# A change to a kernel

A Trainium2 kernel in raw Bass. Each change is traced through the code before it is run; then its result is given, and at the end why.

## The inputs

The reference program's inputs, by name, type and shape:

~~~text
x: float32 [64, 32, 128]
ctx_2048: float32 [64, 257, 256]
L0_xattn_w_qkv: float32 [384, 128]
L0_xattn_w_proj: float32 [128, 128]
L0_xattn_b_proj: float32 [128]
L0_attn_time_maa_x: float32 [1, 1, 128]
L0_attn_time_maa_w: float32 [1, 1, 128]
L0_attn_time_maa_k: float32 [1, 1, 128]
L0_attn_time_maa_v: float32 [1, 1, 128]
L0_attn_time_maa_r: float32 [1, 1, 128]
L0_attn_time_maa_g: float32 [1, 1, 128]
L0_attn_time_maa_w1: float32 [128, 160]
L0_attn_time_maa_w2: float32 [5, 32, 128]
L0_attn_time_decay: float32 [1, 1, 128]
L0_attn_time_decay_w1: float32 [128, 64]
L0_attn_time_decay_w2: float32 [64, 128]
L0_attn_time_faaaa: float32 [16, 8]
L0_attn_W_r: float32 [128, 128]
L0_attn_W_k: float32 [128, 128]
L0_attn_W_v: float32 [128, 128]
L0_attn_W_g: float32 [128, 128]
L0_attn_W_o: float32 [128, 128]
L0_attn_ln_w: float32 [128]
L0_attn_ln_b: float32 [128]
L0_ffn_gate_w: float32 [128, 8]
L0_ffn_Wg: float32 [8, 128, 352]
L0_ffn_Wu: float32 [8, 128, 352]
L0_ffn_Wd: float32 [8, 352, 128]
L0_ffn_Sg: float32 [128, 176]
L0_ffn_Su: float32 [128, 176]
L0_ffn_Sd: float32 [176, 128]
~~~

## The kernel

This version passes the check below. Parts that the changes do not touch are left out, as marked.

~~~python
from contextlib import ExitStack
import concourse.bass as bass
from concourse import mybir
F32 = mybir.dt.float32
F32R = mybir.dt.float32r
ALU = mybir.AluOpType
ACT = mybir.ActivationFunctionType
AX = mybir.AxisListType
P = 128
C = 128
B = 64
N = 32
NT = B * N // P
BLK = 512
NB = B * N // BLK
TPB = BLK // P
SPB = BLK // N
H = 16
D = C // H
G = 4
HG = H // G
NCTX = 257
KC = 2
KEYS = NCTX + N
LN_EPS = 1e-5
GN_EPS = 1e-5 * 64
TM = 32
TD = 64
# ... lines 29 to 34 stand in the diff
TIME_W_DMAS = 20
FFN_W_DMAS = 10
def expert_chunks(width):
    n = -(-width // P)
    size = -(-width // (16 * n)) * 16
    return [(s, min(size, width - s)) for s in range(0, width, size)]
def perceiver_layer(nc, t, out):
# ... lines 42 to 44 left out
    with ExitStack() as whole:
        def sem(name):
            return whole.enter_context(nc.semaphore(name))
        def sb(name, shape, scope=whole):
            return scope.enter_context(nc.sbuf_tensor(name, shape, F32))
        psum = whole.enter_context(nc.psum_tensor("psum", [P, 8, BLK], F32))
        bank = [psum[:, i, :] for i in range(8)]
        x_res = sb("x_res", [P, NT, C])
        x_cen = sb("x_cen", [P, NT, C])
        x_sq = sb("x_sq", [P, NT, C])
        ln_T = sb("ln_T", [P, B * N])
        ln_sum = sb("ln_sum", [P, NT])
        ln_negmean = sb("ln_negmean", [P, NT])
        ln_sqsum = sb("ln_sqsum", [P, NT])
        ln_var = sb("ln_var", [P, NT])
        ln_rstd = sb("ln_rstd", [P, NT])
        minus_half = sb("minus_half", [P, NT])
        ones = sb("ones", [P, G])
        ident = sb("ident", [P, P])
# ... lines 64 to 70 left out
        decay_w1 = sb("decay_w1", [P, TD])
        decay_w2 = sb("decay_w2", [TD, C])
        w_time = sb("w_time", [P, 5, C])
        param_rows = sb("param_rows", [NPAR, C])
# ... lines 75 to 81 stand in the diff
        s_time_w_in = sem("s_time_w_in")
        s_ffn_w_in = sem("s_ffn_w_in")
        s_x_in = [sem(f"s_x_in{i}") for i in range(NB)]
# ... lines 85 to 89 left out
        s_ln_var = sem("s_ln_var")
        s_ln_rstd = sem("s_ln_rstd")
        s_ln_norm = sem("s_ln_norm")
        s_ln_turned = sem("s_ln_turned")
        s_ln_T = sem("s_ln_T")
        s_const = sem("s_const")
        def ln_vector(v, which, x_ready=None):
            at = NB * which
            def centre(n):
                tiles = slice(TPB * n, TPB * n + TPB)
# ... lines 100 to 108 left out
            def variance(n):
                tiles = slice(TPB * n, TPB * n + TPB)
# ... lines 111 to 129 left out
        def ln_scalar_square(act, which, blocks):
            for n in blocks:
                tiles = slice(TPB * n, TPB * n + TPB)
                act.wait_ge(s_ln_cen, NB * which + n + 1)
                nc.scalar.activation(x_sq[:, tiles, :], x_cen[:, tiles, :], ACT.Square).then_inc(s_ln_sq, 1)
# ... lines 135 to 138 left out
        def ln_gpsimd(pool, which):
            for n in range(NB):
                tiles = slice(TPB * n, TPB * n + TPB)
                pool.wait_ge(s_ln_var, NB * which + n + 1)
                nc.gpsimd.tensor_tensor(ln_rstd[:, tiles], ln_var[:, tiles], minus_half[:, tiles],
                                        ALU.pow).then_inc(s_ln_rstd, 1)
        def ln_tensor(pe, which, banks):
            for n in range(NB):
                pe.wait_ge(s_ln_norm, NB * which + n + 1)
                if n >= 2:
                    pe.wait_ge(s_ln_T, NB * which + n - 1)
                for k in range(TPB):
                    last = pe.transpose(bank[banks[n % 2]][:, P * k:P * k + P], x_cen[:, TPB * n + k, :], ident[:])
                last.then_inc(s_ln_turned, 1)
        with ExitStack() as scope:
# ... lines 154 to 213 left out
            S_BANK = [(0, 1), (2, 3)]
            PT_BANK = [4, 5]
            KEY_BANK = bank[6]
# ... lines 217 to 234 left out
            def _(sp):
# ... lines 236 to 253 left out
                sp.dma_start(mix_w2[:], mix_w2_rows[0:4 * TM, :]).then_inc(s_time_w_in, 16)
                sp.dma_start(mix_w2_last[:], mix_w2_rows[4 * TM:5 * TM, :]).then_inc(s_time_w_in, 16)
                sp.dma_start(decay_w1[:], t["L0_attn_time_decay_w1"]).then_inc(s_time_w_in, 16)
                sp.dma_start(decay_w2[:], t["L0_attn_time_decay_w2"]).then_inc(s_time_w_in, 16)
                for k, name in enumerate(["W_r", "W_k", "W_v", "W_g", "W_o"]):
                    sp.dma_start(w_time[:, k, :], t["L0_attn_" + name]).then_inc(s_time_w_in, 16)
                for k, name in enumerate(["time_maa_x", "time_maa_w", "time_maa_k", "time_maa_v", "time_maa_r",
                                          "time_maa_g", "time_decay"]):
                    sp.dma_start(param_rows[k:k + 1, :], t["L0_attn_" + name].rearrange("a b c -> (a b) c")).then_inc(s_time_w_in, 16)
                sp.dma_start(param_rows[PAR_BONUS:PAR_BONUS + 1, :],
                             t["L0_attn_time_faaaa"].rearrange("(a h) d -> a (h d)", a=1)).then_inc(s_time_w_in, 16)
                for k, name in ((PAR_LN_W, "ln_w"), (PAR_LN_B, "ln_b")):
                    sp.dma_start(param_rows[k:k + 1, :], t["L0_attn_" + name].rearrange("(a c) -> a c", a=1)).then_inc(s_time_w_in, 16)
                def expert_weights(turn):
                    if turn == 1:
                        sp.dma_start(w_gate[:], t["L0_ffn_Wg"].rearrange("e h i -> h e i")).then_inc(s_ffn_w_in, 16)
                    elif turn == 2:
# ... lines 271 to 277 stand in the diff
                        sp.dma_start(ws_gate[:], t["L0_ffn_Sg"]).then_inc(s_ffn_w_in, 16)
                        sp.dma_start(ws_up[:], t["L0_ffn_Su"]).then_inc(s_ffn_w_in, 16)
                        for k, (start, size) in enumerate(expert_chunks(IS)):
                            sp.dma_start(ws_down[0:size, k, :], t["L0_ffn_Sd"][start:start + size, :]).then_inc(s_ffn_w_in, 16)
# ... lines 282 to 286 left out
                with sp.Fori(TURNS_WITH_WEIGHTS + 1, B // NSLOT) as turn:
# ... lines 288 to 290 left out
            def _(pool):
# ... lines 292 to 302 left out
                g.affine_select(out=ident[:], in_=ident[:], compare_op=ALU.not_equal, fill=1.0, base=0,
                                pattern=[[-1, P]], channel_multiplier=1)
                g.affine_select(out=head_of[:], in_=head_of[:], compare_op=ALU.is_ge, fill=0.0, base=0,
                                pattern=[[-D, H]], channel_multiplier=1)
                link(g.affine_select(out=quad_of[:], in_=quad_of[:], compare_op=ALU.is_ge, fill=0.0, base=0,
                                     pattern=[[-N, G]], channel_multiplier=1))
                g.affine_select(out=head_of[:], in_=head_of[:], compare_op=ALU.is_ge, fill=0.0, base=D - 1,
                                pattern=[[D, H]], channel_multiplier=-1)
# ... lines 311 to 355 left out
                def step(b, u):
                    if not first(b, 1):
                        pack_own(b - 1, (u + 1) % 2)
                    if not (isinstance(b, int) and b == B - 1):
                        ready_q(b + 1, (u + 1) % 2)
                    ready_v(b, u, u % 2)
                    if not first(b, 1):
                        spread(b - 1, (u + 1) % 2)
# ... lines 364 to 403 left out
                def step(b, u):
                    par = u % 2
                    keys_out(b, (u + 1) % 2, (u + 1) % 2, not first(b, 1),
                             not (isinstance(b, int) and b == B - 1))
                    for h in range(2):
                        act.wait_ge(s_max, 2 * b + (h + 1))
                        if h == 0 and not first(b, 2):
                            act.wait_ge(s_pT, 2 * b - 2)
                            act.wait_ge(s_probs_own, b - 1)
                            act.wait_ge(s_inv, b - 1)
                        for k in range(2):
                            gr = 2 * h + k
                            last = nc.scalar.activation(probs[:, par, gr, :], bank[S_BANK[h][k]][:, 0:KEYS], ACT.Exp,
                                                        bias=neg_max[:, par, gr:gr + 1],
                                                        accum_out=row_sum[:, par, gr:gr + 1])
                        last.then_inc(s_exp, 1)
# ... lines 420 to 585 left out
        w_split = {(name, part): whole.enter_context(nc.sbuf_tensor(f"{name}_{part}", shape, F32R))
                   for name, shape in (("gate", [P, E, I]), ("up", [P, E, I]), ("shared_gate", [P, IS]), ("shared_up", [P, IS]))
                   for part in ("high", "low")}
        s_w_high = sem("s_w_high")
        s_w_low = sem("s_w_low")
        def weight_parts(name, e):
            routed, shared = {"gate": (w_gate, ws_gate), "up": (w_up, ws_up)}[name]
            if e < E:
                return routed[:, e, :], w_split[name, "high"][:, e, :], w_split[name, "low"][:, e, :]
            return shared[:], w_split["shared_" + name, "high"][:], w_split["shared_" + name, "low"][:]
        splits = [(name, e) for e in range(E + 1) for name in ("gate", "up")]
        with ExitStack() as scope:
            def tile(name, shape):
                return sb(name, shape, scope)
# ... lines 600 to 613 left out
            key = tile("key", [P, 2, BLK])
            value = tile("value", [P, BLK])
            gate = tile("gate", [P, 2, BLK])
# ... lines 617 to 620 left out
            read = tile("read", [P, LAG + 1, BLK])
# ... lines 622 to 638 left out
            PROD, Y, POST = (4, 5), bank[6], bank[7]
# ... lines 640 to 871 left out
            def _(v):
                ln_vector(v, 1)
                v.wait_ge(s_params, 1)
                for s in order:
# ... lines 876 to 933 left out
                    elif s[0] == "mean":
# ... lines 935 to 939 left out
                        nc.vector.tensor_tensor(y_cen[:], y_sum[:], POST, ALU.subtract).then_inc(s_y_cen, 1)
                    elif s[0] in ("inverse0", "inverse1"):
                        half = int(s[0][-1])
                        part = slice(BLK // 2 * half, BLK // 2 * (half + 1))
# ... lines 944 to 946 left out
                        nc.vector.reciprocal(y_rstd[:, part], y_std[:, part]).then_inc(s_y_rstd, 1)
                    elif s[0] == "norm":
# ... lines 949 to 951 left out
                        nc.vector.tensor_tensor(y_norm[:], y_cen[:], y_rstd[:], ALU.mult).then_inc(s_y_norm, 1)
                    elif s[0] == "output":
                        v.wait_ge(s_out, n + 1)
# ... lines 955 to 1096 stand in the diff
                done = [0]
                def step(ins):
                    done[0] += 1
                    ins.then_inc(s_top, 1)
                    v.wait_ge(s_top, done[0])
# ... lines 1102 to 1156 stand in the diff
        'L0_attn_time_decay', 'L0_attn_time_decay_w1', 'L0_attn_time_decay_w2', 'L0_attn_time_faaaa',
        'L0_attn_W_r', 'L0_attn_W_k', 'L0_attn_W_v', 'L0_attn_W_g', 'L0_attn_W_o',
        'L0_attn_ln_w', 'L0_attn_ln_b', 'L0_ffn_gate_w', 'L0_ffn_Wg', 'L0_ffn_Wu', 'L0_ffn_Wd',
        'L0_ffn_Sg', 'L0_ffn_Su', 'L0_ffn_Sd']
def kernel(**inputs):
# ... lines 1162 to 1167 left out
    for name in _INS:
        a = _np.ascontiguousarray(inputs[name])
        arrays[f"in_{name}"] = a
        handles[name] = nc.dram_tensor(f"in_{name}", a.shape, _mybir.dt.from_np(a.dtype), kind="ExternalInput").ap()
    out = nc.dram_tensor("out_0", (B, N, C), F32, kind="ExternalOutput").ap()
# ... lines 1173 to 1175 left out
~~~

## The check

Each version is built for the chip and then run in the instruction-level simulator with its race detector on. The run must end, and the outputs must be finite and agree with the reference within bounds. A version can fail by a data race, a semaphore race, a deadlock, NaN or inf, wrong values, a read of memory that it has not written, or a refusal by the build. The simulator fills memory that was never written with NaN and refuses most reads of bytes that still belong to an earlier tile.

## Change 1, to the kernel above

~~~diff
--- before.py
+++ after.py
@@ -29,6 +29,11 @@
 E = 8
 I = 352
 IS = 176
+TOP = 2
+TOKENS = B * N
+SLOTS = P
+NTILE = (TOP * TOKENS + E * (SLOTS - 1)) // SLOTS
+DROW = 384
 PAR_X, PAR_W, PAR_K, PAR_V, PAR_R, PAR_G, PAR_DECAY, PAR_BONUS, PAR_LN_W, PAR_LN_B = range(10)
 NPAR = 10
 W_R, W_K, W_V, W_G, W_O = range(5)
@@ -75,7 +80,7 @@
         gate_w = sb("gate_w", [P, E])
         w_gate = sb("w_gate", [P, E, I])
         w_up = sb("w_up", [P, E, I])
-        w_down = sb("w_down", [P, E, len(expert_chunks(I)), C])
+        w_down = sb("w_down", [P, E * DROW])
         ws_gate = sb("ws_gate", [P, IS])
         ws_up = sb("ws_up", [P, IS])
         ws_down = sb("ws_down", [P, len(expert_chunks(IS)), C])
@@ -271,7 +276,7 @@
                         sp.dma_start(w_up[:], t["L0_ffn_Wu"].rearrange("e h i -> h e i")).then_inc(s_ffn_w_in, 16)
                     elif turn == 3:
                         for k, (start, size) in enumerate(expert_chunks(I)):
-                            sp.dma_start(w_down[0:size, :, k, :],
+                            sp.dma_start(w_down[:].rearrange("p (e k c) -> p e k c", e=E, c=C)[0:size, :, k, :],
                                          t["L0_ffn_Wd"][:, start:start + size, :].rearrange("e i c -> i e c")).then_inc(s_ffn_w_in, 16)
                     else:
                         sp.dma_start(gate_w[:], t["L0_ffn_gate_w"]).then_inc(s_ffn_w_in, 16)
@@ -955,142 +960,398 @@
                         tiles = slice(TPB * n, TPB * n + TPB)
                         nc.vector.tensor_tensor(x_res[:, tiles, :], x_res[:, tiles, :],
                                                 POST.rearrange("p (t c) -> p t c", c=C), ALU.add).then_inc(s_x2, 1)
+        w_flat = {key: w[:].rearrange("p e i -> p (e i)") for key, w in w_split.items() if key[0] in ("gate", "up")}
+        x_rows = nc.dram_tensor("x_rows", (TOKENS, C), F32, kind="Internal").ap()
+        y_rows = nc.dram_tensor("y_rows", (1 + TOP * TOKENS + NTILE * SLOTS, C), F32, kind="Internal").ap()
+        x_rows_tiles = x_rows.rearrange("(t p) c -> p t c", p=P)
+        y_rows_tiles = y_rows[1:1 + TOP * TOKENS, :].rearrange("(m t p) c -> p m t c", p=P, m=TOP)
         with ExitStack() as scope:
-            def tile(name, shape):
-                return sb(name, shape, scope)
-            logits = tile("logits", [P, NT, E])
+            def tile(name, shape, dtype=F32):
+                return scope.enter_context(nc.sbuf_tensor(name, shape, dtype))
+            NTK = TOP * NT
+            CHUNK = 8
+            NCHUNK = NTK // CHUNK
+            NXS = 8
+            NYS = 4
+            LEAD = 7
+            GROUP = 8
+            PIECES = expert_chunks(IS)
+            NPIECE = len(PIECES) * NB
+            DOWN = expert_chunks(I)
             rank = tile("rank", [P, E])
+            segment = tile("segment", [P, E, NT])
+            ahead = tile("ahead", [P, P])
+            all_ones = tile("all_ones", [P, P])
+            row_no = tile("row_no", [P, P])
+            tile_no = tile("tile_no", [P, NTILE])
+            tile_no_e = tile("tile_no_e", [1, NTILE, E])
+            token_no = tile("token_no", [P, NTK])
+            spare_row = tile("spare_row", [P, NTILE])
             best = tile("best", [P, NT])
             is_best = tile("is_best", [P, NT, E])
             best_rank = tile("best_rank", [P, NT])
-            first_hot = tile("first_hot", [P, NT, E])
+            hot = tile("hot", [P, TOP, NT, E])
             others = tile("others", [P, NT, E])
             second = tile("second", [P, NT])
             is_second = tile("is_second", [P, NT, E])
             second_rank = tile("second_rank", [P, NT])
-            second_hot = tile("second_hot", [P, NT, E])
             gap = tile("gap", [P, NT])
             gap_exp = tile("gap_exp", [P, NT])
             gap_den = tile("gap_den", [P, NT])
-            prob_first = tile("prob_first", [P, NT])
-            prob_second = tile("prob_second", [P, NT])
-            share_first = tile("share_first", [P, NT, E])
-            share_second = tile("share_second", [P, NT, E])
-            combine = tile("combine", [P, NT, E])
-            silu = tile("silu", [P, 2, BLK])
-            hidden = tile("hidden", [P, 2, len(expert_chunks(I)), BLK])
-            x_high = scope.enter_context(nc.sbuf_tensor("x_high", [P, B * N], F32R))
-            x_low = scope.enter_context(nc.sbuf_tensor("x_low", [P, B * N], F32R))
+            prob = tile("prob", [P, TOP, NT])
+            reach = tile("reach", [P, E, NT])
+            padded = tile("padded", [P, E], mybir.dt.int32)
+            tiles_of = tile("tiles_of", [P, E], mybir.dt.int32)
+            tiles_end = tile("tiles_end", [P, E])
+            base = tile("base", [P, E])
+            place = tile("place", [P, NT, E])
+            chosen = tile("chosen", [P, TOP, NT, E])
+            slot_no = tile("slot_no", [P, NTK], mybir.dt.int32)
+            slot_tile = tile("slot_tile", [P, NTK], mybir.dt.int32)
+            slot_row = tile("slot_row", [P, NTK], mybir.dt.int32)
+            tile_past = tile("tile_past", [1, NTILE, E])
+            tile_expert = tile("tile_expert", [1, NTILE])
+            tile_owner = tile("tile_owner", [1, 40], mybir.dt.int32)
+            row_hot = tile("row_hot", [P, NTK, P])
+            tile_hot, tile_token = [w_gate[:].rearrange("p e i -> p (e i)")[:, NTK * NTILE * k:NTK * NTILE * (k + 1)]
+                                    .rearrange("p (k t) -> p k t", t=NTILE) for k in range(2)]
+            is_spare = tile("is_spare", [P, NTILE])
+            spare_dest = tile("spare_dest", [P, NTILE])
+            token_int = tile("token_int", [P, NTILE], mybir.dt.int32)
+            source_row = tile("source_row", [P, NTILE], mybir.dt.int32)
+            dest_row = tile("dest_row", [P, NTILE], mybir.dt.uint32)
+            x_high = tile("x_high", [P, TOKENS], F32R)
+            x_low = tile("x_low", [P, TOKENS], F32R)
+            sh_silu = tile("sh_silu", [P, 2, BLK])
+            sh_up = tile("sh_up", [P, 2, BLK])
+            sh_hidden = tile("sh_hidden", [P, 2, len(PIECES), BLK])
+            sh_out = tile("sh_out", [P, 2, BLK])
+            xs = tile("xs", [P, NXS, C])
+            xs_high = tile("xs_high", [P, 2, P], F32R)
+            xs_low = tile("xs_low", [P, 2, P], F32R)
+            ex_silu = tile("ex_silu", [P, 2, I])
+            ex_hidden = tile("ex_hidden", [P, 2, I])
+            ex_hidden_T = tile("ex_hidden_T", [P, 2, len(DOWN) * P])
+            ys = tile("ys", [P, NYS, C])
+            y_in = row_hot[:].rearrange("p (n m t) c -> p n m t c", n=NB, m=TOP)
+            s_consts = sem("s_consts")
+            s_rows_out = sem("s_rows_out")
             s_x_high = sem("s_x_high")
             s_x_low = sem("s_x_low")
             s_logits = sem("s_logits")
-            s_logits_out = sem("s_logits_out")
-            s_rank = sem("s_rank")
             s_top = sem("s_top")
             s_gap_exp = sem("s_gap_exp")
-            s_up = sem("s_up")
-            s_silu = sem("s_silu")
-            s_hidden_done = sem("s_hidden_done")
-            s_down = sem("s_down")
-            s_acc = sem("s_acc")
+            s_counts = sem("s_counts")
+            s_one_hot = sem("s_one_hot")
+            s_tile_token = sem("s_tile_token")
+            s_inverse = sem("s_inverse")
+            s_sh_gate = sem("s_sh_gate")
+            s_sh_up = sem("s_sh_up")
+            s_sh_silu = sem("s_sh_silu")
+            s_sh_up_out = sem("s_sh_up_out")
+            s_sh_hidden = sem("s_sh_hidden")
+            s_sh_down = sem("s_sh_down")
+            s_sh_out = sem("s_sh_out")
+            s_sh_added = sem("s_sh_added")
+            s_xs = [sem(f"s_xs{i}") for i in range(NXS)]
+            s_ys = [sem(f"s_ys{i}") for i in range(NYS)]
+            s_xs_turned = sem("s_xs_turned")
+            s_xs_high = sem("s_xs_high")
+            s_xs_low = sem("s_xs_low")
+            s_ex_gate = sem("s_ex_gate")
+            s_ex_up = sem("s_ex_up")
+            s_ex_silu = sem("s_ex_silu")
+            s_ex_hidden = sem("s_ex_hidden")
+            s_ex_turned = sem("s_ex_turned")
+            s_ex_hidden_T = sem("s_ex_hidden_T")
+            s_ex_down = sem("s_ex_down")
+            s_ex_out = sem("s_ex_out")
+            s_y_in = [sem(f"s_y_in{n}") for n in range(NB)]
+            s_y_first = sem("s_y_first")
+            s_final = sem("s_final")
             s_stored = sem("s_stored")
-            GATE_BANK, UP_BANK, DOWN_BANK = (0, 1), (2, 3), (4, 5)
-            experts = [(e, expert_chunks(I)) for e in range(E)] + [(E, expert_chunks(IS))]
-            NEX = len(experts)
-            pieces = [(e, k, start, size) for e, chunks in experts for k, (start, size) in enumerate(chunks)]
-            NPIECE = len(pieces)
-            assert NPIECE % 2 == 0
-            last_piece = {e: q for q, (e, _, _, _) in enumerate(pieces)}
-            TOP_GAP = 9
-            def over_blocks(eng, body):
-                body(0)
-                with eng.Fori(1, NB) as n:
-                    body(n)
-            def later(n, q):
-                return q >= 2 or not isinstance(n, int)
+            LN_BANK = (6, 7)
+            SH_GATE, SH_UP, SH_DOWN = (0, 1), (2, 3), (4, 5)
+            LOGITS = bank[6][:, 0:NT * E].rearrange("p (t e) -> p t e", e=E)
+            BEFORE = bank[7][:, 0:NT * E].rearrange("p (t e) -> p t e", e=E)
+            TOTAL = bank[7][:, NT * E:2 * NT * E]
+            INVERSE = bank[6][:, 0:NTILE]
+            XT_BANK, G_BANK, U_BANK, HT_BANK, Y_BANK = (0, 1), (2, 3), (4, 5), bank[6], bank[7]
+            TOP_SECOND_HOT, TOP_GAP, TOP_PLACED, TOP_COLS, TOP_ROWS, TOP_PROB = 11, 12, 22, 25, 30, 33
             block = scope.enter_context(nc.Block())
             @block.sync
             def _(sp):
                 for n in range(NB):
-                    sp.wait_ge(s_acc, NEX * (n + 1))
                     tiles = slice(TPB * n, TPB * n + TPB)
+                    sp.wait_ge(s_ln_norm, NB * 2 + n + 1)
+                    sp.dma_start(x_rows_tiles[:, tiles, :], x_cen[:, tiles, :]).then_inc(s_rows_out, 16)
+                for i in range(NYS):
+                    sp.wait_ge(s_ys[i], 16 * len(range(i, NTILE, NYS)))
+                for n in range(NB):
+                    tiles = slice(TPB * n, TPB * n + TPB)
+                    sp.dma_start(y_in[:, n, 0], y_rows_tiles[:, 0, tiles, :]).then_inc(s_y_in[n], 16)
+                    sp.dma_start(y_in[:, n, 1], y_rows_tiles[:, 1, tiles, :]).then_inc(s_y_in[n], 16)
+                for n in range(NB):
+                    tiles = slice(TPB * n, TPB * n + TPB)
+                    sp.wait_ge(s_final, n + 1)
                     sp.dma_start(out_tiles[:, tiles, :], x_res[:, tiles, :]).then_inc(s_stored, 16)
                 sp.wait_ge(s_stored, 16 * NB)
             @block.gpsimd
             def _(pool):
-                for e in range(E):
-                    last = nc.gpsimd.memset(rank[:, e:e + 1], float(E - e))
-                last.then_inc(s_rank, 1)
-                ln_gpsimd(pool, 2)
-                for n in range(NB):
+                g = nc.gpsimd
+                def rstd(n):
+                    tiles = slice(TPB * n, TPB * n + TPB)
+                    pool.wait_ge(s_ln_var, NB * 2 + n + 1)
+                    g.tensor_tensor(ln_rstd[:, tiles], ln_var[:, tiles], minus_half[:, tiles], ALU.pow).then_inc(s_ln_rstd, 1)
+                def low_part(n):
                     cols = slice(BLK * n, BLK * n + BLK)
                     pool.wait_ge(s_ln_T, 2 * NB + n + 1)
                     pool.wait_ge(s_x_high, n + 1)
-                    nc.gpsimd.tensor_tensor(x_low[:, cols], ln_T[:, cols], x_high[:, cols].bitcast(F32),
-                                            ALU.subtract).then_inc(s_x_low, 1)
+                    g.tensor_tensor(x_low[:, cols], ln_T[:, cols], x_high[:, cols].bitcast(F32), ALU.subtract).then_inc(s_x_low, 1)
+                def shared_hidden(n):
+                    if n >= 2:
+                        pool.wait_ge(s_sh_down, n - 1)
+                    for k, (start, size) in enumerate(PIECES):
+                        q = len(PIECES) * n + k
+                        pool.wait_ge(s_sh_silu, q + 1)
+                        pool.wait_ge(s_sh_up_out, q + 1)
+                        g.tensor_tensor(sh_hidden[0:size, n % 2, k, :], sh_silu[0:size, q % 2, :], sh_up[0:size, q % 2, :],
+                                        ALU.mult).then_inc(s_sh_hidden, 1)
+                def shared_add(n):
+                    tiles = slice(TPB * n, TPB * n + TPB)
+                    pool.wait_ge(s_sh_out, n + 1)
+                    g.tensor_tensor(x_res[:, tiles, :], x_res[:, tiles, :],
+                                    sh_out[:, n % 2, :].rearrange("p (t c) -> p t c", c=C), ALU.add).then_inc(s_sh_added, 1)
+                for e in range(E):
+                    g.memset(rank[:, e:e + 1], float(E - e))
+                g.memset(segment[:], 1.0)
+                g.memset(all_ones[:], 1.0)
+                g.memset(ahead[:], -1.0)
+                g.iota(row_no[:], [[1, P]], 0, 0, allow_small_or_imprecise_dtypes=True)
+                g.iota(tile_no[:], [[1, NTILE]], 0, 0, allow_small_or_imprecise_dtypes=True)
+                g.iota(tile_no_e[:], [[1, NTILE], [0, E]], 0, 0, allow_small_or_imprecise_dtypes=True)
+                g.iota(token_no[:], [[P, NTK]], 1, 1, allow_small_or_imprecise_dtypes=True)
+                g.iota(spare_row[:], [[SLOTS, NTILE]], 1 + TOP * TOKENS, 1, allow_small_or_imprecise_dtypes=True).then_inc(s_consts, 1)
+                pool.wait_ge(s_consts, 1)
+                g.memset(segment[:, :, 0:1], 0.0)
+                g.affine_select(out=ahead[:], in_=ahead[:], compare_op=ALU.is_ge, fill=0.0, base=0,
+                                pattern=[[-1, P]], channel_multiplier=1).then_inc(s_consts, 1)
+                rstd(0)
+                rstd(1)
+                low_part(0)
+                rstd(2)
+                low_part(1)
+                rstd(3)
+                low_part(2)
+                shared_hidden(0)
+                low_part(3)
+                for n in range(1, NB):
+                    shared_hidden(n)
+                def gather(i):
+                    slot = i % NXS
+                    if i >= NXS:
+                        pool.wait_ge(s_xs_turned, i - NXS + 1)
+                    g.indirect_dma_start(xs[:, slot, :], None, x_rows,
+                                         bass.IndirectOffsetOnAxis(ap=source_row[:, i:i + 1].bitcast(mybir.dt.uint32), axis=0)).then_inc(s_xs[slot], 16)
+                def scatter(i):
+                    slot = i % NYS
+                    pool.wait_ge(s_ex_out, i + 1)
+                    g.indirect_dma_start(y_rows, bass.IndirectOffsetOnAxis(ap=dest_row[:, i:i + 1], axis=0),
+                                         ys[:, slot, :], None).then_inc(s_ys[slot], 16)
+                pool.wait_ge(s_rows_out, 16 * NB)
+                pool.wait_ge(s_top, TOP_ROWS)
+                for i in range(NTILE + LEAD):
+                    if i < NTILE:
+                        gather(i)
+                    if 0 < i <= NB:
+                        shared_add(i - 1)
+                    if i >= LEAD:
+                        scatter(i - LEAD)
             @block.scalar
             def _(act):
-                ln_scalar_square(act, 2, range(NB - 1))
-                for n in range(NB):
-                    if n == 1:
-                        ln_scalar_square(act, 2, [NB - 1])
+                def evacuate(n):
                     cols = slice(BLK * n, BLK * n + BLK)
                     act.wait_ge(s_ln_turned, NB * 2 + n + 1)
-                    nc.scalar.copy(x_high[:, cols], bank[(6, 7)[n % 2]][:]).then_inc(s_x_high, 1)
-                    nc.scalar.copy(ln_T[:, cols], bank[(6, 7)[n % 2]][:]).then_inc(s_ln_T, 1)
-                act.wait_ge(s_logits, 1)
-                nc.scalar.copy(logits[:].rearrange("p t e -> p (t e)"), bank[6][:, 0:NT * E]).then_inc(s_logits_out, 1)
-                act.wait_ge(s_top, TOP_GAP)
-                nc.scalar.activation(gap_exp[:], gap[:], ACT.Exp).then_inc(s_gap_exp, 1)
-                def body(n):
-                    for q, (e, k, start, size) in enumerate(pieces):
-                        act.wait_ge(s_up, NPIECE * n + (q + 1))
-                        if later(n, q):
-                            act.wait_ge(s_hidden_done, NPIECE * n + (q - 1))
-                        nc.scalar.activation(silu[0:size, q % 2, :], bank[GATE_BANK[q % 2]][0:size], ACT.Silu).then_inc(s_silu, 1)
-                over_blocks(act, body)
+                    nc.scalar.copy(x_high[:, cols], bank[LN_BANK[n % 2]][:]).then_inc(s_x_high, 1)
+                    nc.scalar.copy(ln_T[:, cols], bank[LN_BANK[n % 2]][:]).then_inc(s_ln_T, 1)
+                def shared_parts(n):
+                    for k, (start, size) in enumerate(PIECES):
+                        q = len(PIECES) * n + k
+                        if q >= 2:
+                            act.wait_ge(s_sh_hidden, q - 1)
+                        act.wait_ge(s_sh_gate, q + 1)
+                        nc.scalar.activation(sh_silu[0:size, q % 2, :], bank[SH_GATE[q % 2]][0:size], ACT.Silu).then_inc(s_sh_silu, 1)
+                        act.wait_ge(s_sh_up, q + 1)
+                        nc.scalar.copy(sh_up[0:size, q % 2, :], bank[SH_UP[q % 2]][0:size]).then_inc(s_sh_up_out, 1)
+                def shared_out(n):
+                    act.wait_ge(s_sh_down, n + 1)
+                    if n >= 2:
+                        act.wait_ge(s_sh_added, n - 1)
+                    nc.scalar.copy(sh_out[:, n % 2, :], bank[SH_DOWN[n % 2]][:]).then_inc(s_sh_out, 1)
+                ln_scalar_square(act, 2, range(NB - 1))
+                evacuate(0)
+                ln_scalar_square(act, 2, [NB - 1])
+                evacuate(1)
+                shared_parts(0)
+                evacuate(2)
+                evacuate(3)
+                shared_parts(1)
+                shared_parts(2)
+                shared_out(0)
+                shared_out(1)
+                shared_parts(3)
+                def high_part(i):
+                    act.wait_ge(s_xs_turned, i + 1)
+                    if i >= 2:
+                        act.wait_ge(s_ex_up, i - 1)
+                    nc.scalar.copy(xs_high[:, i % 2, :], bank[XT_BANK[i % 2]][:, 0:P]).then_inc(s_xs_high, 1)
+                def silu(i):
+                    act.wait_ge(s_ex_gate, i + 1)
+                    if i >= 2:
+                        act.wait_ge(s_ex_hidden, i - 1)
+                    nc.scalar.activation(ex_silu[:, i % 2, :], bank[G_BANK[i % 2]][:, 0:I], ACT.Silu).then_inc(s_ex_silu, 1)
+                def hidden_T(i):
+                    act.wait_ge(s_ex_turned, i + 1)
+                    if i >= 2:
+                        act.wait_ge(s_ex_down, i - 1)
+                    nc.scalar.copy(ex_hidden_T[:, i % 2, 0:2 * P], HT_BANK[:, 0:2 * P])
+                    nc.scalar.copy(ex_hidden_T[0:DOWN[2][1], i % 2, 2 * P:3 * P],
+                                   HT_BANK[0:DOWN[2][1], 2 * P:3 * P]).then_inc(s_ex_hidden_T, 1)
+                high_part(0)
+                shared_out(2)
+                shared_out(3)
+                for i in range(NTILE + 1):
+                    if i + 1 < NTILE:
+                        high_part(i + 1)
+                    if i < NTILE:
+                        silu(i)
+                    if i:
+                        hidden_T(i - 1)
+                    if i == 1:
+                        act.wait_ge(s_top, TOP_GAP)
+                        nc.scalar.activation(gap_exp[:], gap[:], ACT.Exp).then_inc(s_gap_exp, 1)
             @block.tensor
             def _(pe):
-                ln_tensor(pe, 2, (6, 7))
-                pe.wait_ge(s_ln_T, 3 * NB)
-                for k in range(NT):
-                    last = pe.matmul(bank[6][:, E * k:E * k + E], ln_T[:, P * k:P * k + P], gate_w[:], start=True, stop=True)
-                last.then_inc(s_logits, 1)
                 pe.wait_ge(s_ffn_w_in, 16 * FFN_W_DMAS)
-                pe.wait_ge(s_x_high, NB)
-                pe.wait_ge(s_x_low, NB)
                 pe.wait_ge(s_w_high, len(splits))
                 pe.wait_ge(s_w_low, len(splits))
-                def split_product(out, name, e, start, size, n):
-                    exact, high, low = weight_parts(name, e)
-                    cols = bass.ds(n * BLK, BLK)
+                def turn_rows(n):
+                    pe.wait_ge(s_ln_norm, NB * 2 + n + 1)
+                    if n >= 2:
+                        pe.wait_ge(s_ln_T, NB * 2 + n - 1)
+                    for k in range(TPB):
+                        last = pe.transpose(bank[LN_BANK[n % 2]][:, P * k:P * k + P], x_cen[:, TPB * n + k, :], ident[:])
+                    last.then_inc(s_ln_turned, 1)
+                def shared_product(out, name, start, size, n):
+                    _, high, low = weight_parts(name, E)
+                    cols = slice(BLK * n, BLK * n + BLK)
                     pe.matmul(out, high[:, start:start + size], x_high[:, cols], start=True, stop=False)
                     pe.matmul(out, high[:, start:start + size], x_low[:, cols], start=False, stop=False)
                     return pe.matmul(out, low[:, start:start + size], x_high[:, cols], start=False, stop=True)
-                def down(n, e, chunks):
-                    pe.wait_ge(s_hidden_done, NPIECE * n + (last_piece[e] + 1))
-                    if later(n, e):
-                        pe.wait_ge(s_acc, NEX * n + (e - 1))
+                def shared_up(n):
+                    pe.wait_ge(s_x_low, n + 1)
+                    for k, (start, size) in enumerate(PIECES):
+                        q = len(PIECES) * n + k
+                        if q >= 2:
+                            pe.wait_ge(s_sh_silu, q - 1)
+                        shared_product(bank[SH_GATE[q % 2]][0:size], "gate", start, size, n).then_inc(s_sh_gate, 1)
+                        if q >= 2:
+                            pe.wait_ge(s_sh_up_out, q - 1)
+                        shared_product(bank[SH_UP[q % 2]][0:size], "up", start, size, n).then_inc(s_sh_up, 1)
+                def shared_down(n):
+                    pe.wait_ge(s_sh_hidden, len(PIECES) * (n + 1))
+                    if n >= 2:
+                        pe.wait_ge(s_sh_out, n - 1)
                     for k in range(TPB):
-                        for c, (start, size) in enumerate(chunks):
-                            w = w_down[0:size, e, c, :] if e < E else ws_down[0:size, c, :]
-                            last = pe.matmul(bank[DOWN_BANK[e % 2]][:, C * k:C * k + C],
-                                             hidden[0:size, e % 2, c, P * k:P * k + P], w,
-                                             start=(c == 0), stop=(c == len(chunks) - 1))
-                    last.then_inc(s_down, 1)
-                def body(n):
-                    for e, chunks in experts:
-                        for q, (e_, k, start, size) in enumerate(pieces):
-                            if e_ != e:
-                                continue
-                            if later(n, q):
-                                pe.wait_ge(s_hidden_done, NPIECE * n + (q - 1))
-                            split_product(bank[GATE_BANK[q % 2]][0:size], "gate", e, start, size, n)
-                            split_product(bank[UP_BANK[q % 2]][0:size], "up", e, start, size, n).then_inc(s_up, 1)
-                        if e:
-                            down(n, *experts[e - 1])
-                    down(n, *experts[-1])
-                over_blocks(pe, body)
+                        for c, (start, size) in enumerate(PIECES):
+                            last = pe.matmul(bank[SH_DOWN[n % 2]][:, C * k:C * k + C], sh_hidden[0:size, n % 2, c, P * k:P * k + P],
+                                             ws_down[0:size, c, :], start=(c == 0), stop=(c == len(PIECES) - 1))
+                    last.then_inc(s_sh_down, 1)
+                turn_rows(0)
+                turn_rows(1)
+                shared_up(0)
+                turn_rows(2)
+                turn_rows(3)
+                pe.wait_ge(s_ln_T, 3 * NB)
+                for k in range(NT):
+                    last = pe.matmul(LOGITS[:, k, :], ln_T[:, P * k:P * k + P], gate_w[:], start=True, stop=True)
+                last.then_inc(s_logits, 1)
+                shared_up(1)
+                shared_up(2)
+                shared_down(0)
+                shared_down(1)
+                pe.wait_ge(s_consts, 2)
+                pe.wait_ge(s_top, TOP_SECOND_HOT)
+                for m in range(TOP):
+                    pe.matmul(BEFORE.rearrange("p t e -> p (t e)"), ahead[:], hot[:, m].rearrange("p t e -> p (t e)"),
+                              start=(m == 0), stop=(m == TOP - 1))
+                for m in range(TOP):
+                    last = pe.matmul(TOTAL, all_ones[:], hot[:, m].rearrange("p t e -> p e t"),
+                                     start=(m == 0), stop=(m == TOP - 1))
+                last.then_inc(s_counts, 1)
+                shared_up(3)
+                shared_down(2)
+                for c in range(NCHUNK):
+                    pe.wait_ge(s_one_hot, 2 * c + 2)
+                    pe.wait_ge(s_tile_token, c + 1)
+                    for k in range(CHUNK * c, CHUNK * c + CHUNK):
+                        last = pe.matmul(INVERSE, row_hot[:, k, :], tile_token[:, k, :], start=(k == 0), stop=(k == NTK - 1))
+                last.then_inc(s_inverse, 1)
+                shared_down(3)
+                def owners(first):
+                    return nc.values_load_multi_w_load_instructions(
+                        tile_owner[0:1, first:first + GROUP], engines=(mybir.EngineType.PE,), min_val=0, max_val=E - 1,
+                        skip_runtime_bounds_check_because="a sum of at most E - 1 ones, clamped")[1]
+                def turn_slots(i):
+                    pe.wait_ge(s_xs[i % NXS], 16 * (i // NXS + 1))
+                    if i >= 2:
+                        pe.wait_ge(s_xs_low, i - 1)
+                    pe.transpose(bank[XT_BANK[i % 2]][:, 0:P], xs[:, i % NXS, :], ident[:]).then_inc(s_xs_turned, 1)
+                def expert_product(out, name, i, col):
+                    cols = bass.ds(col, I)
+                    pe.matmul(out, xs_high[:, i % 2, :], w_flat[name, "high"][:, cols], start=True, stop=False)
+                    pe.matmul(out, xs_high[:, i % 2, :], w_flat[name, "low"][:, cols], start=False, stop=False)
+                    return pe.matmul(out, xs_low[:, i % 2, :], w_flat[name, "high"][:, cols], start=False, stop=True)
+                def expert_up(i, col):
+                    pe.wait_ge(s_xs_low, i + 1)
+                    if i >= 2:
+                        pe.wait_ge(s_ex_silu, i - 1)
+                    expert_product(bank[G_BANK[i % 2]][:, 0:I], "gate", i, col).then_inc(s_ex_gate, 1)
+                    if i >= 2:
+                        pe.wait_ge(s_ex_hidden, i - 1)
+                    expert_product(bank[U_BANK[i % 2]][:, 0:I], "up", i, col).then_inc(s_ex_up, 1)
+                def turn_hidden(i):
+                    pe.wait_ge(s_ex_hidden, i + 1)
+                    if i:
+                        pe.wait_ge(s_ex_hidden_T, i)
+                    for c, (start, size) in enumerate(DOWN):
+                        last = pe.transpose(HT_BANK[0:size, P * c:P * c + P], ex_hidden[:, i % 2, start:start + size], ident[:])
+                    last.then_inc(s_ex_turned, 1)
+                def expert_down(i, col):
+                    pe.wait_ge(s_ex_hidden_T, i + 1)
+                    if i:
+                        pe.wait_ge(s_ex_out, i)
+                    for c, (start, size) in enumerate(DOWN):
+                        last = pe.matmul(Y_BANK[:, 0:C], ex_hidden_T[0:size, i % 2, P * c:P * c + P],
+                                         w_down[0:size, bass.ds(col + C * c, C)], start=(c == 0), stop=(c == len(DOWN) - 1))
+                    last.then_inc(s_ex_down, 1)
+                pe.wait_ge(s_top, TOP_COLS)
+                pe.wait_ge(s_sh_added, NB - 2)
+                turn_slots(0)
+                owner = []
+                for i in range(NTILE + 2):
+                    if i % GROUP == 0 and i < NTILE:
+                        owner += owners(i)
+                    if i + 1 < NTILE:
+                        turn_slots(i + 1)
+                    if i < NTILE:
+                        if i == 0:
+                            pe.wait_ge(s_sh_out, NB)
+                        expert_up(i, owner[i] * I)
+                    if 0 < i <= NTILE:
+                        turn_hidden(i - 1)
+                    if i >= 2:
+                        expert_down(i - 2, owner[i - 2] * DROW)
             @block.vector
             def _(v):
                 ln_vector(v, 2)
@@ -1102,55 +1363,107 @@
                 def over_experts(a):
                     return a[:].unsqueeze(2).broadcast_to([P, NT, E])
                 ranks = rank[:].unsqueeze(1).broadcast_to([P, NT, E])
-                v.wait_ge(s_logits_out, 1)
-                v.wait_ge(s_rank, 1)
-                step(nc.vector.tensor_reduce(best[:], logits[:], AX.X, ALU.max))
-                step(nc.vector.tensor_tensor(is_best[:], logits[:], over_experts(best), ALU.is_equal))
+                v.wait_ge(s_consts, 2)
+                v.wait_ge(s_logits, 1)
+                step(nc.vector.tensor_reduce(best[:], LOGITS, AX.X, ALU.max))
+                step(nc.vector.tensor_tensor(is_best[:], LOGITS, over_experts(best), ALU.is_equal))
                 step(nc.vector.tensor_tensor(is_best[:], is_best[:], ranks, ALU.mult))
                 step(nc.vector.tensor_reduce(best_rank[:], is_best[:], AX.X, ALU.max))
-                step(nc.vector.tensor_tensor(first_hot[:], is_best[:], over_experts(best_rank), ALU.is_equal))
-                step(nc.vector.scalar_tensor_tensor(others[:], first_hot[:], -3e38, logits[:], ALU.mult, ALU.add))
+                step(nc.vector.tensor_tensor(hot[:, 0], is_best[:], over_experts(best_rank), ALU.is_equal))
+                step(nc.vector.scalar_tensor_tensor(others[:], hot[:, 0], -3e38, LOGITS, ALU.mult, ALU.add))
                 step(nc.vector.tensor_reduce(second[:], others[:], AX.X, ALU.max))
                 step(nc.vector.tensor_tensor(is_second[:], others[:], over_experts(second), ALU.is_equal))
-                step(nc.vector.tensor_tensor(gap[:], second[:], best[:], ALU.subtract))
                 step(nc.vector.tensor_tensor(is_second[:], is_second[:], ranks, ALU.mult))
                 step(nc.vector.tensor_reduce(second_rank[:], is_second[:], AX.X, ALU.max))
-                step(nc.vector.tensor_tensor(second_hot[:], is_second[:], over_experts(second_rank), ALU.is_equal))
-                v.wait_ge(s_gap_exp, 1)
-                step(nc.vector.tensor_scalar(gap_den[:], gap_exp[:], 1.0, None, ALU.add))
-                step(nc.vector.reciprocal(prob_first[:], gap_den[:]))
-                step(nc.vector.tensor_tensor(prob_second[:], gap_exp[:], prob_first[:], ALU.mult))
-                step(nc.vector.tensor_tensor(share_first[:], first_hot[:], over_experts(prob_first), ALU.mult))
-                step(nc.vector.tensor_tensor(share_second[:], second_hot[:], over_experts(prob_second), ALU.mult))
-                step(nc.vector.tensor_tensor(combine[:], share_first[:], share_second[:], ALU.add))
-                def accumulate(n, e):
-                    v.wait_ge(s_down, NEX * n + (e + 1))
-                    if not (isinstance(n, int) and e == 0):
-                        v.wait_ge(s_acc, NEX * n + e)
-                    out_bank = bank[DOWN_BANK[e % 2]]
-                    if e < E:
-                        for k in range(TPB):
-                            row = x_res[:, bass.ds(n * TPB + k, 1), :].rearrange("p a c -> p (a c)")
-                            share = combine[:, bass.ds(n * TPB + k, 1), e:e + 1].rearrange("p a e -> p (a e)")
-                            last = nc.vector.scalar_tensor_tensor(row, out_bank[:, C * k:C * k + C], share, row, ALU.mult, ALU.add)
-                    else:
-                        rows = x_res[:, bass.ds(n * TPB, TPB), :]
-                        last = nc.vector.tensor_tensor(rows, out_bank.rearrange("p (t c) -> p t c", c=C), rows, ALU.add)
-                    last.then_inc(s_acc, 1)
-                def body(n):
-                    for e, chunks in experts:
-                        for q, (e_, k, start, size) in enumerate(pieces):
-                            if e_ != e:
-                                continue
-                            v.wait_ge(s_silu, NPIECE * n + (q + 1))
-                            if k == 0 and later(n, e):
-                                v.wait_ge(s_down, NEX * n + (e - 1))
-                            nc.vector.tensor_tensor(hidden[0:size, e % 2, k, :], silu[0:size, q % 2, :],
-                                                    bank[UP_BANK[q % 2]][0:size], ALU.mult).then_inc(s_hidden_done, 1)
-                        if e:
-                            accumulate(n, e - 1)
-                    accumulate(n, E)
-                over_blocks(v, body)
+                step(nc.vector.tensor_tensor(hot[:, 1], is_second[:], over_experts(second_rank), ALU.is_equal))
+                assert done[0] == TOP_SECOND_HOT
+                step(nc.vector.tensor_tensor(gap[:], second[:], best[:], ALU.subtract))
+                assert done[0] == TOP_GAP
+                v.wait_ge(s_counts, 1)
+                step(nc.vector.tensor_tensor_scan(reach[:].rearrange("p e t -> p (e t)"), segment[:].rearrange("p e t -> p (e t)"),
+                                                  TOTAL, 0.0, ALU.mult, ALU.add))
+                step(nc.vector.tensor_scalar(padded[:], reach[:, :, NT - 1], float(SLOTS - 1), None, ALU.add))
+                step(nc.vector.tensor_scalar(tiles_of[:], padded[:], 7, None, ALU.arith_shift_right))
+                step(nc.vector.tensor_tensor_scan(tiles_end[:], all_ones[:, 0:E], tiles_of[:], 0.0, ALU.mult, ALU.add))
+                step(nc.vector.tensor_tensor(base[:], tiles_end[:], tiles_of[:], ALU.subtract))
+                step(nc.vector.scalar_tensor_tensor(place[:], base[:].unsqueeze(1).broadcast_to([P, NT, E]), float(SLOTS),
+                                                    reach[:].rearrange("p e t -> p t e"), ALU.mult, ALU.add))
+                step(nc.vector.tensor_tensor(place[:], place[:], BEFORE, ALU.add))
+                step(nc.vector.tensor_tensor(chosen[:], hot[:], place[:].unsqueeze(1).broadcast_to([P, TOP, NT, E]), ALU.mult))
+                step(nc.vector.tensor_reduce(slot_no[:], chosen[:].rearrange("p m t e -> p (m t) e"), AX.X, ALU.max))
+                nc.vector.tensor_scalar(slot_row[:], slot_no[:], SLOTS - 1, None, ALU.bitwise_and)
+                step(nc.vector.tensor_scalar(slot_tile[:], slot_no[:], 7, None, ALU.arith_shift_right))
+                assert done[0] == TOP_PLACED
+                for c in range(NCHUNK):
+                    k = slice(CHUNK * c, CHUNK * c + CHUNK)
+                    nc.vector.tensor_tensor(tile_hot[:, k, :], tile_no[:].unsqueeze(1).broadcast_to([P, CHUNK, NTILE]),
+                                            slot_tile[:, k].unsqueeze(2).broadcast_to([P, CHUNK, NTILE]),
+                                            ALU.is_equal).then_inc(s_one_hot, 1)
+                    nc.vector.tensor_tensor(row_hot[:, k, :], row_no[:].unsqueeze(1).broadcast_to([P, CHUNK, P]),
+                                            slot_row[:, k].unsqueeze(2).broadcast_to([P, CHUNK, P]),
+                                            ALU.is_equal).then_inc(s_one_hot, 1)
+                    v.wait_ge(s_one_hot, 2 * c + 1)
+                    nc.vector.tensor_tensor(tile_token[:, k, :], tile_hot[:, k, :],
+                                            token_no[:, k].unsqueeze(2).broadcast_to([P, CHUNK, NTILE]),
+                                            ALU.mult).then_inc(s_tile_token, 1)
+                step(nc.vector.tensor_tensor(tile_past[:], tiles_end[0:1, :].unsqueeze(1).broadcast_to([1, NTILE, E]),
+                                             tile_no_e[:], ALU.is_le))
+                step(nc.vector.tensor_reduce(tile_expert[:], tile_past[:], AX.X, ALU.add))
+                step(nc.vector.tensor_scalar(tile_owner[:, 0:NTILE], tile_expert[:], float(E - 1), None, ALU.min))
+                assert done[0] == TOP_COLS
+                v.wait_ge(s_inverse, 1)
+                step(nc.vector.tensor_scalar(token_int[:], INVERSE, -1.0, None, ALU.add))
+                step(nc.vector.tensor_scalar(source_row[:], token_int[:], TOKENS - 1, None, ALU.bitwise_and))
+                step(nc.vector.tensor_scalar(is_spare[:], INVERSE, 0.0, None, ALU.is_equal))
+                step(nc.vector.tensor_tensor(spare_dest[:], is_spare[:], spare_row[:], ALU.mult))
+                step(nc.vector.tensor_tensor(dest_row[:], spare_dest[:], INVERSE, ALU.add))
+                assert done[0] == TOP_ROWS
+                def low_part(i):
+                    v.wait_ge(s_xs_high, i + 1)
+                    if i >= 2:
+                        v.wait_ge(s_ex_up, i - 1)
+                    nc.vector.tensor_tensor(xs_low[:, i % 2, :], bank[XT_BANK[i % 2]][:, 0:P], xs_high[:, i % 2, :].bitcast(F32),
+                                            ALU.subtract).then_inc(s_xs_low, 1)
+                def hidden(i):
+                    v.wait_ge(s_ex_silu, i + 1)
+                    v.wait_ge(s_ex_up, i + 1)
+                    if i >= 2:
+                        v.wait_ge(s_ex_turned, i - 1)
+                    nc.vector.tensor_tensor(ex_hidden[:, i % 2, :], ex_silu[:, i % 2, :], bank[U_BANK[i % 2]][:, 0:I],
+                                            ALU.mult).then_inc(s_ex_hidden, 1)
+                def down_out(i):
+                    v.wait_ge(s_ex_down, i + 1)
+                    if i >= NYS:
+                        v.wait_ge(s_ys[i % NYS], 16 * (i // NYS))
+                    nc.vector.tensor_copy(ys[:, i % NYS, :], Y_BANK[:, 0:C]).then_inc(s_ex_out, 1)
+                low_part(0)
+                for i in range(NTILE + 2):
+                    if i + 1 < NTILE:
+                        low_part(i + 1)
+                    if i < NTILE:
+                        hidden(i)
+                    if i >= 2:
+                        down_out(i - 2)
+                    if i == 3:
+                        v.wait_ge(s_gap_exp, 1)
+                        step(nc.vector.tensor_scalar(gap_den[:], gap_exp[:], 1.0, None, ALU.add))
+                        step(nc.vector.reciprocal(prob[:, 0], gap_den[:]))
+                        step(nc.vector.tensor_tensor(prob[:, 1], gap_exp[:], prob[:, 0], ALU.mult))
+                        assert done[0] == TOP_PROB
+                v.wait_ge(s_sh_added, NB)
+                for n in range(NB):
+                    v.wait_ge(s_y_in[n], 32)
+                    for k in range(TPB):
+                        row = x_res[:, TPB * n + k, :]
+                        last = nc.vector.scalar_tensor_tensor(row, y_in[:, n, 0, k, :], prob[:, 0, TPB * n + k:TPB * n + k + 1],
+                                                              row, ALU.mult, ALU.add)
+                    last.then_inc(s_y_first, 1)
+                    v.wait_ge(s_y_first, n + 1)
+                    for k in range(TPB):
+                        row = x_res[:, TPB * n + k, :]
+                        last = nc.vector.scalar_tensor_tensor(row, y_in[:, n, 1, k, :], prob[:, 1, TPB * n + k:TPB * n + k + 1],
+                                                              row, ALU.mult, ALU.add)
+                    last.then_inc(s_final, 1)
 _INS = ['x', 'ctx_2048', 'L0_xattn_w_qkv', 'L0_xattn_w_proj', 'L0_xattn_b_proj',
         'L0_attn_time_maa_x', 'L0_attn_time_maa_w', 'L0_attn_time_maa_k', 'L0_attn_time_maa_v',
         'L0_attn_time_maa_r', 'L0_attn_time_maa_g', 'L0_attn_time_maa_w1', 'L0_attn_time_maa_w2',
~~~

### Trace

1. Hunks in order.
- Constants: `NTILE = (4096 + 8*127)//128 = 39`, `DROW = 384`; `NT = 16`, `NB = 4`, `NTK = 32`, `NCHUNK = 4`.
- `w_down` becomes flat `[P, 3072]` and its DMA uses a rearranged view.
- FFN scope: DRAM `x_rows` and `y_rows` (9089 rows), routing tiles, `tile_owner [1, 40]`, `tile_hot` and `tile_token` laid over `w_gate`, `y_in` over `row_hot`, new semaphores, and new roles for banks 0 to 7.
- All five engine programs are rewritten as shared expert, routing, gather, 39 expert tiles, scatter and combine.
- Last hunk: the vector routing reads `LOGITS` from PSUM, builds slots, and drops `accumulate` with its waits on `s_down` and `s_acc`.

2. Shapes. `expert_chunks(352)` gives n = 3 and size 128, so the chunks are 128, 128, 96, and 3*128 = 384 = `DROW`. `expert_chunks(176)` gives 96 and 80. The alias needs 2*32*39 = 2496 columns of 2816. `y_in` splits the 32 rows as 4*2*4. All fit.

3. Space. `w_split` holds 4*11264 + 4*704 = 47872 B per partition. `w_gate`, `w_up` and `w_down` add about 35 KiB, and the four x tiles 32 KiB. The new scope has 16 KiB for `row_hot`, 16 KiB for `x_high`/`x_low`, 20 KiB for the shared tiles, about 17 KiB for the expert tiles and under 10 KiB of small tiles. The printed total is near 200 KiB. Lines 64 to 70 are left out, so the sum cannot be completed.

4. Step counts on `s_top`. Eleven steps reach `hot[:, 1]` (11) and `gap` is 12. Nine steps reach `slot_no` (21) and `slot_tile` is 22. Three more give 25, five give 30, three give 33. Every assert matches. The `slot_row` instruction carries no increment of its own. It precedes the stepped `slot_tile` instruction in the vector queue, which the Trainium skill (PSUM — Partial Sum Buffer) describes as strict FIFO, and vector waits for `s_top` 22 before the `row_hot` compare.

5. Bank 6 (transposes, `LOGITS`, `INVERSE`, `HT_BANK`). `LOGITS` is written after `pe.wait_ge(s_ln_T, 3 * NB)`, so block 2 has been evacuated. The vector reads end at step 6, and PE writes `INVERSE` only after waiting on `s_top` 11 and `s_one_hot`. `INVERSE` is read through step 30. `turn_hidden(0)` waits `s_ex_hidden` 1, which vector raises after step 30. Ordered.

6. The `BEFORE` group finishes both matmuls before the `TOTAL` start clears the bits, and clearing bits leaves the data readable. Vector reads both after `s_counts`. `expert_down(0)` follows `s_ex_hidden_T` 1, which comes long after those reads.

7. Reuse of banks 0 to 5. `turn_slots(0)` and `turn_slots(1)` write banks 0 and 1, last read by the Silu of q = 6 and 7. PE has passed `shared_down(3)`, which waits `s_sh_hidden` 8, and that follows `s_sh_silu` 8 and `s_sh_up_out` 8. This also covers `G_BANK` (2, 3). `U_BANK` (4, 5) is covered by `pe.wait_ge(s_sh_out, NB)` at i = 0. Scalar and vector both read an XT bank, and `low_part` waits `s_xs_high` first, so they do not collide.

8. Is there a cycle around `s_sh_added`?
- PE waits for 2 before `turn_slots(0)`. Pool gives `shared_add(0)` and `shared_add(1)` at i = 1, 2, needing `s_sh_out` 2, which scalar raises early.
- `shared_add(2)` needs `shared_out(2)`, behind `high_part(0)`, which needs only `turn_slots(0)` and gather 0.
- `shared_down(2)` and `shared_down(3)` need `s_sh_out` 1 and 2.
- Pool order is `gather(i)` then `scatter(i-7)`. `gather(8)` waits `s_xs_turned` 1.
- `down_out(4)` waits `s_ys[0]` 16, from `scatter(0)` at pool i = 7, which needs `s_ex_out` 1.
- PE `turn_slots(i+1)` needs gather i+1. Pool reaches it after `scatter(i-7)`, which needs `expert_down(i-7)`, issued five trips earlier.
No cycle appears.

9. DMA semaphores.
- `gather(i)` reuses a slot only after the transpose of i-8, which waited for the previous full 16.
- `scatter(i)` follows `down_out(i)`, which waited `16 * (i // NYS)`.
- Final counts are 160, 160, 160 and 144, matching `len(range(i, 39, 4))`.
- `s_rows_out` and `s_y_in[n]` are waited at their full totals, 64 and 32.
Each wait has one meaning.

10. The alias on `w_gate`. The earlier readers of `w_gate` are the weight splits, which are left out. Vector writes `tile_hot` after `s_counts`, raised by PE after its waits on `s_w_high` and `s_w_low` at `len(splits)`. `y_in` overwrites `row_hot` after all scatters, which follow `s_inverse`. `x_res` is handed over by `v.wait_ge(s_sh_added, NB)`.

11. Slot values. `ahead` is -1 where partition ≥ column, so `BEFORE` is minus the count at rows ≥ j. `reach` is inclusive over tiles, so `place` runs from `base*128` to `base*128 + count - 1` without repeats. `token_no` is 1 + p + 128k, which matches the layout `(m t p)` offset by one row. For a spare slot, -1 & 2047 = 2047, a valid source row, and the destination is unique, at most 4097 + 38*128 + 127 = 9088. Values and bounds hold.

12. Who writes `tile_owner`? The tile is `[1, 40]`. Its only writer is `tensor_scalar(tile_owner[:, 0:NTILE], ...)`, which covers columns 0 to 38. No memset in the pool list names it. PE calls `owners(i)` at i = 0, 8, 16, 24 and 32, each loading `tile_owner[0:1, first:first + GROUP]`. At i = 32 the slice is 32:40 and includes column 39. No printed line writes those four bytes under this name. They hold either nothing or the data of a tile from the earlier scope. `owner[39]` is never used afterwards, but the load itself reads it. This happens on every schedule, at PE trip 32.

13. Earlier risks.
- `x_rows` is fully written before the gathers, by `pool.wait_ge(s_rows_out, 16 * NB)`.
- `hidden_T` copies only 96 partitions of the third chunk, and `expert_down` reads the same 96.
- `w_down` rows 96 to 127 of chunk 2 are never read.
- Each vector instruction has at most one PSUM input, GpSimd touches no PSUM, and the indirect DMAs issue from GpSimd.
- The Trainium skill does not say whether the builder accepts int32 outputs of float ALU operations or register-offset float32r moving operands. No refusal can be derived from the printed lines.

14. Weighing. The waits close in steps 5 to 10, and the routing arithmetic is sound. The one fault certain on every schedule is the load of column 39 of `tile_owner`. A build refusal or a space overflow would come earlier but is not shown by the code. The forecast is a stop at `owners(32)` on a read of bytes that this tile never wrote. A pass remains possible only if register loads escape that check.

Verdict before the run: it reads memory that it has not written, or goes out of bounds (chance of passing: 22 in 100).

### Result

The version read memory that it had not written, or went out of bounds.

~~~text
RuntimeError: Attempt to read data for sbuf tensor tile_owner (id: 127) accessed memory that's potentially conflicting with
  - diff (line 54, 
~~~

## Trying a fix

Step 12 found it. The message names `tile_owner` (id 127), whose column 39 `owners(32)` loads unwritten; its conflict entry points at line 54 and is cut there. A repair must write that column before PE's `TOP_COLS` wait; Pool's constants do so and keep `GROUP` whole.

~~~diff
--- before.py
+++ after.py
@@ -1127,4 +1127,5 @@
                 g.memset(segment[:], 1.0)
                 g.memset(all_ones[:], 1.0)
+                g.memset(tile_owner[:, NTILE:40], 0)
                 g.memset(ahead[:], -1.0)
                 g.iota(row_no[:], [[1, P]], 0, 0, allow_small_or_imprecise_dtypes=True)
~~~

Column 39 is written ahead of the increment of `s_consts` in Pool's queue, and PE waits for `s_consts` 2 long before `owners(32)`. Vector writes only columns 0 to 38, so the writes do not overlap. No count or space total changes, and 0 lies within the bounds 0 to `E - 1`. What remains is a fault hidden behind this stop, in the indirect DMAs, the register-offset products or the final combine. Chance of passing: 80 in 100.

The patched version passed the check.

The run confirms step 12: with column 39 written, the check passes; a chip was not tried. The patch cures the fault, for `owners(32)` now loads a 0 within its declared bounds, and it gives up nothing. It changes no value that the kernel uses, because `owner[39]` is dropped with or without it. "A repair must write that column before PE's `TOP_COLS` wait" is too strong: a write ordered before `owners(32)` serves, and so does another place, the slice in `owners`, if it ends at `NTILE`.

## Why change 1 failed

The deciding rule is the check's own: most reads of bytes not written under the tile's name are refused, and a register load is such a read even when its value is dropped. The message names the other tile, `diff`, so it reports bytes that the simulator still counts as those of an earlier tile. Before the change `tile_owner` did not exist: the expert numbers came from Python loops, so these lines loaded no table. By the code only the checker objects, since the stale value feeds no address.

The trace in hindsight. Step 12 decided it, by the right cause. One number of step 3 is false: the small tiles of the new scope sum to 11808 B per partition, not under 10 KiB, because a `[1, ...]` tile reserves its bytes on all partitions; the forecast did not rest on it. Steps 3 and 10 rested on left-out lines: the space total and the readers of `w_gate`. The message settles that register loads do not escape the check. The build accepted the space, the int32 outputs and the register-offset float32r operands. The patched version adds one memset and changes no wait, so the simulator accepts the waits as the change wrote them.

To carry over. When a tile is declared wider than the count its writer covers and is read in fixed-size groups, compute the last group's slice and compare it with the written columns, register loads included, even if the extra value is unused.
